# A change to a kernel

A Trainium2 kernel in raw Bass. Each change is traced through the code before it is run; then its result is given, and at the end why.

## The reference

~~~python
import numpy as np
import jax
import jax.numpy as jnp
def _softmax(x, axis=-1):
    return jax.nn.softmax(x, axis=axis)
def _gelu(x):
    return jax.nn.gelu(x, approximate=True)
def _silu(x):
    return jax.nn.silu(x)
def _sigmoid(x):
    return jax.nn.sigmoid(x)
def _layernorm(x, axis=-1, eps=1e-05):
    m = jnp.mean(x, axis=axis, keepdims=True)
    v = jnp.var(x, axis=axis, keepdims=True)
    return (x - m) / jnp.sqrt(v + eps)
def _scatter_add(tgt, idx, src, axis=0):
    return tgt.at[idx].add(src)
def _segment_sum(src, seg, n):
    return jax.ops.segment_sum(src, seg, n)
kernel_name = 'mk_seq_preln_d1_jaxref_r8_edafed'
def setup_inputs(seed: int=0):
    np.random.seed(seed)
    _w = jnp.asarray
    def _L0_attn_setup():
        import jax, jax.numpy as jnp
        import numpy as np
        B, S, HID = (2, 256, 512)
        H, P, N, G, K = (128, 64, 128, 8, 4)
        INTER = H * P
        CONV_DIM = INTER + 2 * G * N
        CHUNK = 128
        EPS = 1e-05
        DT_MIN, DT_MAX = (0.0, 100.0)
        def _segsum(a):
            c = a.shape[-1]
            s = jnp.cumsum(a, axis=-1)
            diff = s[..., :, None] - s[..., None, :]
            mask = jnp.tril(jnp.ones((c, c), dtype=bool))
            return jnp.where(mask, diff, -jnp.inf)
        key = jax.random.key(seed)
        ks = jax.random.split(key, 4)
        proj = INTER + CONV_DIM + H
        return {'x': jax.random.normal(ks[0], (B, S, HID), jnp.float32), 'in_proj_w': jax.random.normal(ks[1], (proj, HID), jnp.float32) * 0.02, 'conv_w': jax.random.normal(ks[2], (CONV_DIM, 1, K), jnp.float32) * 0.2, 'conv_b': jnp.zeros((CONV_DIM,), jnp.float32), 'dt_bias': jnp.ones((H,), jnp.float32), 'A_log': jnp.log(jnp.arange(1, H + 1, dtype=jnp.float32)), 'D': jnp.ones((H,), jnp.float32), 'norm_w': jnp.ones((INTER,), jnp.float32), 'out_proj_w': jax.random.normal(ks[3], (HID, INTER), jnp.float32) * 0.02}
    _L0_attn_in = _L0_attn_setup()
    def _L0_ffn_setup():
        import jax, jax.numpy as jnp
        import numpy as np
        B_SZ, S, D_IN, D_OUT = (4, 512, 512, 512)
        E, R = (16, 16)
        key = jax.random.key(seed)
        ks = jax.random.split(key, 6)
        x = jax.random.normal(ks[0], (B_SZ, S, D_IN), dtype=jnp.float32)
        W = jax.random.normal(ks[1], (D_OUT, D_IN), dtype=jnp.float32) * (1.0 / np.sqrt(D_IN))
        b = jax.random.normal(ks[2], (D_OUT,), dtype=jnp.float32) * 0.01
        A = jax.random.normal(ks[3], (E, R, D_IN), dtype=jnp.float32) * (1.0 / np.sqrt(D_IN))
        Bw = jax.random.normal(ks[4], (E, D_OUT, R), dtype=jnp.float32) * (1.0 / np.sqrt(R))
        probs = jax.random.uniform(ks[5], (E,), dtype=jnp.float32)
        probs = probs / jnp.sum(probs)
        return {'x': x, 'W': W, 'b': b, 'A': A, 'B': Bw, 'probs': probs}
    _L0_ffn_in = _L0_ffn_setup()
    _d = {'L0_attn_x': _L0_attn_in['x'], 'L0_attn_in_proj_w': _L0_attn_in['in_proj_w'], 'L0_attn_conv_w': _L0_attn_in['conv_w'], 'L0_attn_conv_b': _L0_attn_in['conv_b'], 'L0_attn_dt_bias': _L0_attn_in['dt_bias'], 'L0_attn_A_log': _L0_attn_in['A_log'], 'L0_attn_D': _L0_attn_in['D'], 'L0_attn_norm_w': _L0_attn_in['norm_w'], 'L0_attn_out_proj_w': _L0_attn_in['out_proj_w'], 'L0_ffn_W': _L0_ffn_in['W'], 'L0_ffn_b': _L0_ffn_in['b'], 'L0_ffn_A': _L0_ffn_in['A'], 'L0_ffn_B': _L0_ffn_in['B'], 'L0_ffn_probs': _L0_ffn_in['probs']}
    _x0 = _d['L0_attn_x']
    _d['L0_attn_x'] = jax.random.normal(jax.random.fold_in(jax.random.key(seed), 1), (2, 512, 512), dtype=_x0.dtype)
    del _x0
    return _d
def reference(L0_attn_x, L0_attn_in_proj_w, L0_attn_conv_w, L0_attn_conv_b, L0_attn_dt_bias, L0_attn_A_log, L0_attn_D, L0_attn_norm_w, L0_attn_out_proj_w, L0_ffn_W, L0_ffn_b, L0_ffn_A, L0_ffn_B, L0_ffn_probs):
    def _L0_attn_ref(x, in_proj_w, conv_w, conv_b, dt_bias, A_log, D, norm_w, out_proj_w):
        import jax, jax.numpy as jnp
        import numpy as np
        B, S, HID = (2, 256, 512)
        H, P, N, G, K = (128, 64, 128, 8, 4)
        INTER = H * P
        CONV_DIM = INTER + 2 * G * N
        CHUNK = 128
        EPS = 1e-05
        DT_MIN, DT_MAX = (0.0, 100.0)
        def _segsum(a):
            c = a.shape[-1]
            s = jnp.cumsum(a, axis=-1)
            diff = s[..., :, None] - s[..., None, :]
            mask = jnp.tril(jnp.ones((c, c), dtype=bool))
            return jnp.where(mask, diff, -jnp.inf)
        b, s, _ = x.shape
        proj = jnp.einsum('bsd,ed->bse', x, in_proj_w)
        gate = proj[..., :INTER]
        hBC = proj[..., INTER:INTER + CONV_DIM]
        dt = proj[..., INTER + CONV_DIM:]
        xc = jnp.transpose(hBC, (0, 2, 1))
        xc = jax.lax.conv_general_dilated(xc, conv_w, (1,), [(K - 1, 0)], dimension_numbers=('NCH', 'OIH', 'NCH'), feature_group_count=CONV_DIM)
        xc = xc + conv_b[None, :, None]
        hBC = jax.nn.silu(jnp.transpose(xc, (0, 2, 1)))
        hs = hBC[..., :INTER].reshape(b, s, H, P)
        Bm = hBC[..., INTER:INTER + G * N].reshape(b, s, G, N)
        Cm = hBC[..., INTER + G * N:].reshape(b, s, G, N)
        A = -jnp.exp(A_log)
        dt = jnp.clip(jax.nn.softplus(dt + dt_bias), DT_MIN, DT_MAX)
        rep = H // G
        Bh = jnp.repeat(Bm, rep, axis=2)
        Ch = jnp.repeat(Cm, rep, axis=2)
        nc = s // CHUNK
        xch = (hs * dt[..., None]).reshape(b, nc, CHUNK, H, P)
        Bc = Bh.reshape(b, nc, CHUNK, H, N)
        Cc = Ch.reshape(b, nc, CHUNK, H, N)
        A_dt = (dt * A).reshape(b, nc, CHUNK, H).transpose(0, 3, 1, 2)
        A_cum = jnp.cumsum(A_dt, axis=-1)
        L = jnp.exp(_segsum(A_dt))
        Y_diag = jnp.einsum('bzlhn,bzshn,bhzls,bzshp->bzlhp', Cc, Bc, L, xch)
        decay_states = jnp.exp(A_cum[..., -1:] - A_cum)
        states = jnp.einsum('bzlhn,bhzl,bzlhp->bzhpn', Bc, decay_states, xch)
        states_p = jnp.concatenate([jnp.zeros_like(states[:, :1]), states], axis=1)
        A_last = jnp.pad(A_cum[..., -1], ((0, 0), (0, 0), (1, 0)))
        decay_chunk = jnp.exp(_segsum(A_last))
        new_states = jnp.einsum('bhzc,bchpn->bzhpn', decay_chunk, states_p)
        prev = new_states[:, :-1]
        Y_off = jnp.einsum('bzlhn,bzhpn,bhzl->bzlhp', Cc, prev, jnp.exp(A_cum))
        Y = (Y_diag + Y_off).reshape(b, s, H, P) + hs * D[None, None, :, None]
        y = Y.reshape(b, s, INTER)
        g = y * jax.nn.silu(gate)
        gg = g.reshape(b, s, G, INTER // G)
        var = jnp.mean(gg * gg, axis=-1, keepdims=True)
        gg = gg * jax.lax.rsqrt(var + EPS)
        out = gg.reshape(b, s, INTER) * norm_w
        return jnp.einsum('bsi,oi->bso', out, out_proj_w)
    def _L0_ffn_ref(x, W, b, A, B, probs):
        import jax, jax.numpy as jnp
        import numpy as np
        B_SZ, S, D_IN, D_OUT = (4, 512, 512, 512)
        E, R = (16, 16)
        out = jnp.einsum('bsd,od->bso', x, W) + b
        h = jnp.einsum('bsd,erd->bser', x, A)
        contrib = jnp.einsum('bser,e,eor->bso', h, probs, B)
        return out + contrib
    x = L0_attn_x
    x = x + _L0_attn_ref(_layernorm(x, axis=-1), L0_attn_in_proj_w, L0_attn_conv_w, L0_attn_conv_b, L0_attn_dt_bias, L0_attn_A_log, L0_attn_D, L0_attn_norm_w, L0_attn_out_proj_w)
    x = x + _L0_ffn_ref(_layernorm(x, axis=-1), L0_ffn_W, L0_ffn_b, L0_ffn_A, L0_ffn_B, L0_ffn_probs)
    return x
_drawn_inputs = setup_inputs
def setup_inputs(seed=0):
    import zlib
    import numpy as np
    out = dict(_drawn_inputs(seed))
    spreads = {'L0_attn_conv_b': (0.0, 0.1),
     'L0_attn_dt_bias': (1.0, 0.6),
     'L0_attn_D': (1.0, 0.2),
     'L0_attn_norm_w': (1.0, 0.2)}
    factors = {'L0_attn_A_log': 8.0, 'L0_ffn_b': 8.0}
    for name, (base, spread) in spreads.items():
        noise = np.random.default_rng([zlib.crc32(name.encode()), seed]).standard_normal(out[name].shape)
        drawn = base * np.exp(spread * noise) if base else spread * noise
        out[name] = jnp.asarray(drawn.astype(out[name].dtype))
    for name, factor in factors.items():
        out[name] = (out[name] * factor).astype(out[name].dtype)
    return out
~~~

## The kernel

This version passes the check below. Parts that the changes do not touch are left out, as marked.

~~~python
from contextlib import ExitStack
import numpy as np
import concourse.bass as bass
from concourse import mybir
F32 = mybir.dt.float32
F32R = mybir.dt.float32r
ALU = mybir.AluOpType
ACT = mybir.ActivationFunctionType
BATCH, SEQ, HID = 2, 512, 512
HEADS, HEAD_DIM, STATE, GROUPS, TAPS = 128, 64, 128, 8, 4
INTER = HEADS * HEAD_DIM
P = 128
CHUNKS = SEQ // P
KT = HID // P
UNITS = INTER // GROUPS // P
PAIR = P // HEAD_DIM
GH = HEADS // GROUPS
TILES = 2 + 2 * UNITS
B_TILE, C_TILE = 4, 5
# ... lines 20 to 25 left out
RAW, SPLIT, OUT_RAW = 6, 3, 4
H_SLOTS = 4
EARLY = UNITS - 4
# ... lines 29 to 35 stand in the diff
def over_groups(eng, body):
    body(None, (0, 0, 0))
    body((0, 0, 0), (1, 1, 0))
# ... lines 39 to 44 left out
def unit(this, nxt, j):
    at = this if j < UNITS else nxt
    return None if at is None else (at[0], at[1], j % UNITS)
def build(nc, x, w_in, w_dt, conv_bc, unit_cols, dt_bias, a_log, w_out, w_dense, lora_a, lora_b, probs,
          bias, out):
    scratch = lambda name, shape: nc.dram_tensor(name, shape, F32, kind="Internal").ap()
    sums_dram = scratch("sums_dram", [STEPS * UNITS, PAIR * SEQ])
    grown_dram = scratch("grown_dram", [STEPS * UNITS, PAIR * SEQ])
# ... lines 53 to 56 left out
    x_tokens = x.rearrange("b (c p) d -> p (b c) d", p=P)
    out_tokens = out.rearrange("b (c p) d -> p (b c) d", p=P)
    with ExitStack() as ctx:
        sb = lambda name, shape, dt=F32: ctx.enter_context(nc.sbuf_tensor(name, shape, dt))
# ... lines 61 to 67 stand in the diff
                   sb("w_low", [P, SPLIT, KT, P], F32R), sb("tap_bc", [P, 2, TAPS + 1]),
                   sb("cols", [P, UNITS, TAPS + 3]), sb("hs", [P, H_SLOTS, SEQ]))
        sem = lambda name: ctx.enter_context(nc.semaphore(name))
        loads = ([sem(f"raw_in{i}") for i in range(RAW)], sem("tap_bc_in"), [sem(f"cols_in{i}") for i in range(2)],
# ... lines 72 to 84 stand in the diff
    raw_in, tap_bc_in, cols_in, stored, dense_stored = loads
    w_high_ready, w_low_ready, projected, tap0_ready, tap_chain, conv_ready = counts
    TB = BATCH * CHUNKS
    ER = lora_a.shape[0] // P
    TURNS = 4
    lora_bank = [bank[i] for i in (3, 6, 7, 3)]
    with ExitStack() as ctx:
        sb = lambda name, shape, dt=F32: ctx.enter_context(nc.sbuf_tensor(name, shape, dt))
        sem = lambda name: ctx.enter_context(nc.semaphore(name))
        sums, grown = sb("head_sums", [P, BATCH, CHUNKS * P]), sb("head_grown", [P, BATCH, CHUNKS * P])
# ... lines 95 to 109 left out
                             "decay"))
        la, lb = sb("la", [P, ER, HID]), sb("lb", [P, ER, HID])
        pr = sb("pr", [P, ER])
# ... lines 113 to 119 stand in the diff
        (wdt_ready, a_exp_ready, a_ready, dt_product, z_ready, abs_ready, exp_ready, one_ready, log_ready,
         inverse_ready, lost_ready, ratio_ready, log1p_ready, softplus_ready, dt_ready, dta_ready,
         sums_ready, grown_ready, chunk_ready,
         decay_ready) = (
            sem(n) for n in ("wdt_ready", "a_exp_ready", "a_ready", "dt_product", "z_ready", "abs_ready", "exp_ready",
# ... lines 125 to 127 left out
        table_turned, table_ready, lora_ready, lora_product, dense_ready = (
            sem(n) for n in ("table_turned", "table_ready", "lora_ready", "lora_product", "dense_ready"))
        block = ctx.enter_context(nc.Block())
        @block.sync
        def _(sp):
            for tb in range(CHUNKS):
                sp.dma_start(xt[:, tb], x_tokens[:, tb]).then_inc(x_in[tb], 16)
            sp.dma_start(wdt[:].rearrange("p k f -> p (k f)"), w_dt).then_inc(small_in, 16)
            for tb in range(CHUNKS, TB):
                sp.dma_start(xt[:, tb], x_tokens[:, tb]).then_inc(x_in[tb], 16)
            sp.dma_start(dtb[:], dt_bias).then_inc(small_in, 16)
# ... lines 139 to 142 left out
            for t in range(RAW):
                sp.dma_start(raw[:, t].rearrange("p k f -> p (k f)"), w_in[0, t]).then_inc(raw_in[t], 16)
            sp.dma_start(tap_bc[:].rearrange("p t k -> p (t k)"), conv_bc[0]).then_inc(tap_bc_in, 16)
            sp.dma_start(cols[:, 0:UNITS // 2].rearrange("p q k -> p (q k)"), unit_cols[0]).then_inc(cols_in[0], 16)
            sp.dma_start(wd[:], w_dense.rearrange("(k p) d -> p k d", p=P)).then_inc(wd_in, 16)
            sp.dma_start(mixed[:], x_tokens[:, 0:CHUNKS]).then_inc(mixed_in, 16)
            by_head = lambda t: t.rearrange("(b q) (r n) -> b (q r) n", b=BATCH, r=PAIR)
            chunk_by_head = chunk_dram.rearrange("(b g) (h c) -> b (g h) c", b=BATCH, c=CHUNKS)
            for t in range(RAW, PRELOADED):
                sp.wait_ge(w_low_ready, t + 1 - RAW)
                sp.dma_start(raw[:, t % RAW].rearrange("p k f -> p (k f)"), w_in[0, t]).then_inc(raw_in[t % RAW], 16)
            sp.wait_ge(dense_ready, KT)
            sp.dma_start(dense_dram, dense[:].rearrange("p k d -> p (k d)")).then_inc(dense_stored, 16)
            for b in range(BATCH):
                sp.wait_ge(sums_ready, b + 1)
                sp.dma_start(by_head(sums_dram)[b], sums[:, b]).then_inc(stored[b], 16)
# ... lines 159 to 165 left out
                  .then_inc(stored[b], 16)
            sp.wait_ge(mixed_in, 16)
# ... lines 168 to 186 stand in the diff
                    pe.wait_ge(low_ready, tb + 1 - TURNS)
                for k in range(KT):
                    mm = pe.transpose(bank[tb % TURNS][:, k * P:(k + 1) * P], xn[:, tb % 2, k * P:(k + 1) * P],
                                      ident[:])
                mm.then_inc(turned, 1)
            def dt_of(b):
                pe.wait_ge(low_ready, CHUNKS * (b + 1))
                for k in range(KT):
                    pe.matmul(bank[4 + b][:], wdt_high[:, k], x_high[:, b, k], start=(k == 0), stop=False)
                    pe.matmul(bank[4 + b][:], wdt_high[:, k], x_low[:, b, k], start=False, stop=False)
                    mm = pe.matmul(bank[4 + b][:], wdt_low[:, k], x_high[:, b, k], start=False, stop=(k == KT - 1))
# ... lines 198 to 238 left out
        def _(s):
            def std_of(tb):
                s.wait_ge(moments_ready, tb + 1)
                s.activation(std[:, tb:tb + 1], moments[:, tb, 1:2], ACT.Sqrt, bias=eps_col[:]).then_inc(std_ready, 1)
            def high_of(tb):
                b, c = tb // CHUNKS, tb % CHUNKS
                s.wait_ge(turned, tb + 1)
                s.activation(x_high[:, b, :, c * P:(c + 1) * P],
                             bank[tb % TURNS][:].rearrange("p (k t) -> p k t", k=KT),
                             ACT.Copy).then_inc(high_ready, 1)
            def exp_of(b):
# ... lines 250 to 252 left out
                s.activation(small[:, b], small[:, b], ACT.Exp, scale=-1.0).then_inc(exp_ready, 1)
            def log_of(b):
                s.wait_ge(one_ready, b + 1)
                s.activation(logged[:, b], one_plus[:, b], ACT.Ln).then_inc(log_ready, 1)
# ... lines 257 to 263 stand in the diff
                    std_of(tb)
                if tb >= 2:
                    high_of(tb - 2)
                if tb == 4:
                    s.wait_ge(small_in, 48)
                    s.activation(wdt_high[:], wdt[:], ACT.Copy).then_inc(wdt_ready, 1)
            s.activation(a_neg[:], alog[:], ACT.Exp).then_inc(a_exp_ready, 1)
            s.wait_ge(lora_in, 48)
            for r in range(ER):
                s.activation(lb[:, r], lb[:, r], ACT.Copy, scale=pr[:, r:r + 1]).then_inc(lora_ready, 1)
            for t in range(SPLIT):
                s.wait_ge(raw_in[t], 16)
                s.activation(w_high[:, t], raw[:, t], ACT.Copy).then_inc(w_high_ready, 1)
# ... lines 277 to 286 left out
            for b in range(BATCH):
                s.wait_ge(sums_ready, b + 1)
                s.activation(grown[:, b], sums[:, b], ACT.Exp).then_inc(grown_ready, 1)
                for c in range(CHUNKS):
                    at = slice(c * P, (c + 1) * P)
# ... lines 292 to 295 left out
                s.activation(chunk_decay[:, b], grown[:, b, P - 1::P], ACT.Copy).then_inc(chunk_ready, 1)
        @block.vector
        def _(v):
# ... lines 299 to 307 left out
            def normed(tb):
                v.wait_ge(moments_ready, tb + 1)
                v.wait_ge(rstd_ready, tb + 1)
                if tb >= 2:
                    v.wait_ge(turned, tb - 1)
                v.tensor_scalar(xn[:, tb % 2], xt[:, tb], moments[:, tb, 0:1], rstd[:, tb:tb + 1],
                                ALU.subtract, ALU.mult).then_inc(xn_ready, 1)
            def low_of(tb):
                b, c = tb // CHUNKS, tb % CHUNKS
                at = slice(c * P, (c + 1) * P)
                v.wait_ge(high_ready, tb + 1)
                v.tensor_tensor(x_low[:, b, :, at], bank[tb % TURNS][:].rearrange("p (k t) -> p k t", k=KT),
                                x_high[:, b, :, at].bitcast(F32), ALU.subtract).then_inc(low_ready, 1)
            def z_of(b):
                v.wait_ge(dt_product, b + 1)
                v.tensor_scalar(z[:, b], bank[4 + b][:], dtb[:, 0:1], None, ALU.add).then_inc(z_ready, 1)
            def one_plus_of(b):
                v.wait_ge(exp_ready, b + 1)
                v.tensor_scalar(one_plus[:, b], small[:, b], 1.0, None, ALU.add).then_inc(one_ready, 1)
            def lost_of(b):
                v.wait_ge(one_ready, b + 1)
                v.scalar_tensor_tensor(out=lost[:, b], in0=one_plus[:, b], scalar=1.0, in1=small[:, b],
                                       op0=ALU.subtract, op1=ALU.subtract).then_inc(lost_ready, 1)
            def ratio_of(b):
                v.wait_ge(lost_ready, b + 1)
                v.wait_ge(inverse_ready, b + 1)
                v.tensor_tensor(lost[:, b], lost[:, b], inverse[:, b], ALU.mult).then_inc(ratio_ready, 1)
            def log1p_of(b):
                v.wait_ge(ratio_ready, b + 1)
                v.wait_ge(log_ready, b + 1)
                v.tensor_tensor(logged[:, b], logged[:, b], lost[:, b], ALU.subtract).then_inc(log1p_ready, 1)
# ... lines 339 to 346 left out
            def dta_of(b):
                v.wait_ge(dt_ready, b + 1)
                v.tensor_scalar(dta[:, b], dt[:, b], a_neg[:, 0:1], None, ALU.mult).then_inc(dta_ready, 1)
            def sums_of(b):
                v.wait_ge(dta_ready, b + 1)
                for c in range(CHUNKS):
                    at = slice(c * P, (c + 1) * P)
# ... lines 354 to 356 left out
            def table_of(i):
                b, kind = i // 3, i % 3
                v.wait_ge(table_turned, i + 1)
                v.tensor_copy(table[:, b, :, kind].rearrange("p g (h c) -> p c g h", c=CHUNKS),
                              bank[4 + i % 2][:].rearrange("p (c g h) -> p c g h", c=CHUNKS, g=2 * GROUPS))\
                 .then_inc(table_ready, 1)
# ... lines 363 to 365 left out
            for tb in range(TB + 3):
# ... lines 367 to 376 left out
                if tb == 5:
                    v.wait_ge(wdt_ready, 1)
                    v.tensor_tensor(wdt_low[:], wdt[:], wdt_high[:].bitcast(F32), ALU.subtract).then_inc(wdt_ready, 1)
            v.wait_ge(a_exp_ready, 1)
            v.tensor_scalar(a_neg[:], a_neg[:], -1.0, None, ALU.mult).then_inc(a_ready, 1)
# ... lines 382 to 405 left out
            table_of(0)
            v.wait_ge(tap0_ready, 1)
            for i in range(1, TAPS):
                if i > 1:
                    v.wait_ge(tap_chain, i - 1)
                v.scalar_tensor_tensor(out=hs[:, 0, i:], in0=bank[0][:, 0:SEQ - i],
                                       scalar=cols[:, 0, TAPS - 1 - i:TAPS - i], in1=hs[:, 0, i:],
                                       op0=ALU.mult, op1=ALU.add)\
                 .then_inc(tap_chain if i < TAPS - 1 else conv_ready, 1)
                if i < 3:
# ... lines 416 to 422 stand in the diff
    turn_bank = bank[3]
    diag_bank = bank[4:6]
    state_bank = bank[6]
    carry_bank = bank[7]
    out_banks = (diag_bank[0], diag_bank[1], carry_bank, state_bank)
    last_out_banks = (*in_bank, turn_bank)
    xn_bank, product_bank = diag_bank, (carry_bank, state_bank)
    LATER = CHUNKS - 1
    raw, w_high, w_low, tap_bc, cols, hs = buffers
    raw_in, tap_bc_in, cols_in, tables_stored, dense_stored = loads
    w_high_ready, w_low_ready, projected, tap0_ready, tap_chain, conv_ready = counts
    with ExitStack() as ctx:
        sb = lambda name, shape, dt=F32: ctx.enter_context(nc.sbuf_tensor(name, shape, dt))
        sem = lambda name: ctx.enter_context(nc.semaphore(name))
        out_high, out_low = sb("out_high", [P, UNITS, HID], F32R), sb("out_low", [P, UNITS, HID], F32R)
        y_high, y_low = sb("y_high", [P, UNITS, SEQ], F32R), sb("y_low", [P, UNITS, SEQ], F32R)
        out_raw = sb("out_raw", [P, OUT_RAW, HID])
        sums = sb("sums", [P, 2, PAIR, CHUNKS, P])
        scores = sb("scores", [P, 2, PAIR, CHUNKS, P])
        grown = sb("grown_rows", [P, 2, LATER, P])
        gate = sb("gate", [P, H_SLOTS, SEQ])
        xdt = sb("xdt", [P, 2, CHUNKS, PAIR, HEAD_DIM])
        xdecay = sb("xdecay", [P, 2, LATER, PAIR, HEAD_DIM])
        state = sb("state", [P, LATER, PAIR, HEAD_DIM])
        y = sb("y", [P, 2, SEQ])
        squares, square_sum = sb("squares", [P, SEQ]), sb("square_sum", [P, SEQ])
        bc_conv = sb("bc_conv", [P, 2, SEQ])
        b_feat, c_feat = sb("b_feat", [P, SEQ]), sb("c_feat", [P, SEQ])
        b_tok = sb("b_tok", [P, LATER, STATE])
        bc = sb("bc", [P, CHUNKS, P])
# ... lines 453 to 455 left out
        out_raw_in = [sem(f"out_raw_in{i}") for i in range(OUT_RAW)]
        sums_in = [sem(f"sums_in{i}") for i in range(2)]
# ... lines 458 to 468 stand in the diff
        bc_silu, b_turned, b_tok_ready, bc_product, bc_ready, var_done, std_ready, rstd_ready = (
            sem(n) for n in ("bc_silu", "b_turned", "b_tok_ready", "bc_product", "bc_ready", "var_done",
                             "std_ready", "rstd_ready"))
        out_done, mixed_ready = sem("out_done"), sem("mixed_ready")
        TB = BATCH * CHUNKS
        first_mixed = raw[:, 0:CHUNKS].rearrange("p c k f -> p c (k f)")
        dense, dense_high, dense_low = x_high[:, 0].bitcast(F32), x_low[:, 0], x_high[:, 0]
        bias_row = bc_conv[:, 0]
        xa = [first_mixed[:, c] for c in range(CHUNKS)] + [mixed[:, c] for c in range(CHUNKS)]
# ... lines 478 to 481 left out
        (dense_in, bias_in, mean_ready, ln_std_ready, ln_rstd_ready, xn_ready, xt_turned, xt_high_ready, xt_ready,
         product, biased, ready, stored) = (
            sem(n) for n in ("dense_in", "bias_in", "mean_ready", "ln_std_ready", "ln_rstd_ready", "xn_ready2",
                             "xt_turned", "xt_high_ready", "xt_ready",
                             "product", "biased", "result_ready", "stored2"))
        stats_link, dense_high_ready, dense_low_ready = (
            sem(n) for n in ("stats_link", "dense_high_ready", "dense_low_ready"))
        block = ctx.enter_context(nc.Block())
        def tiles_of(this, nxt, j, bc=True):
# ... lines 491 to 500 left out
        DT, SUMS, DECAY = range(3)
        def table_of(kind, q):
            return tables[:, q // HALF, kind, PAIR * (q % HALF):PAIR * (q % HALF + 1)]
        @block.sync
        def _(sp):
# ... lines 506 to 509 left out
            def load_tables(step, g, b, half):
# ... lines 511 to 517 left out
                at = slice(half * GH // 2, (half + 1) * GH // 2)
# ... lines 519 to 521 left out
            def body(this, nxt):
                for j in range(UNITS):
# ... lines 524 to 562 left out
                    if j == 3 and this is not None:
                        reached(sp, conv_ready, (step - 1) * CONVS + CONV_OF[C_TILE] + 1)
                        sp.dma_start(tap_bc[:].rearrange("p t k -> p (t k)"), conv_bc[g]).then_inc(tap_bc_in, 16)
                if nxt is not None and isinstance(nxt[0], int) and nxt[0] == GROUPS:
                    sp.wait_ge(mixed_ready, CHUNKS * GROUPS)
                    sp.dma_start(mixed_dram, mixed[:].rearrange("p c d -> p (c d)")).then_inc(mixed_store, 16)
                    sp.wait_ge(mixed_store, 16)
                    sp.dma_start(mixed[:], x_tokens[:, CHUNKS:]).then_inc(mixed_load, 16)
# ... lines 571 to 583 left out
        def _(pe):
# ... lines 585 to 623 left out
            def out_product(this, nxt, c, units=range(UNITS)):
                step, to = this[0], (last_out_banks if nxt is None else out_banks)[c]
                for q in units:
# ... lines 627 to 629 left out
                    at = slice(c * P, (c + 1) * P)
# ... lines 631 to 635 left out
            def body(this, nxt):
                for j in range(UNITS):
                    now, ahead, second = (unit(this, nxt, j + i) for i in range(3))
# ... lines 639 to 672 left out
                    if ahead:
                        u, s = ahead[0] * UNITS + ahead[2], ahead[2] % H_SLOTS
                        pe.wait_ge(hs_ready, u + 1)
                        reached(pe, xdt_ready, u)
                        if ahead[2] == 1:
                            pe.wait_ge(bc_ready, ahead[0] + 1)
                        for c in range(CHUNKS):
                            mm = pe.transpose(turn_bank[:, c * P:(c + 1) * P], hs[:, s, c * P:(c + 1) * P], ident[:])
                        mm.then_inc(turned, 1)
# ... lines 682 to 703 left out
                if nxt is not None:
                    pe.wait_ge(bc_silu, 2 * nxt[0] + 2)
                    pe.wait_ge(xdt_ready, nxt[0] * UNITS + 1)
# ... lines 707 to 715 left out
                if nxt is not None:
                    pe.wait_ge(b_tok_ready, nxt[0] + 1)
                    for c in range(CHUNKS):
                        at = slice(c * P, (c + 1) * P)
                        mm = pe.matmul(turn_bank[:, at], b_feat[:, at], c_feat[:, at], start=True, stop=True)
                    mm.then_inc(bc_product, 1)
# ... lines 722 to 736 left out
        def _(s):
# ... lines 738 to 743 left out
            def high_part(step, t):
# ... lines 745 to 749 left out
                s.activation(w_high[:, t % SPLIT], raw[:, t % RAW], ACT.Copy).then_inc(w_high_ready, 1)
            def finish(step, q):
# ... lines 752 to 754 left out
                s.activation(y_high[:, q], y[:, q % 2], ACT.Copy, scale=norm_col[:, q:q + 1]).then_inc(y_high_ready, 1)
# ... lines 756 to 761 left out
            def norm_std(b):
                s.wait_ge(mean_ready, b + 1)
                at = slice(b * CHUNKS, (b + 1) * CHUNKS)
                s.activation(std[:, at], moments[:, at, 1], ACT.Sqrt, bias=eps_col[:]).then_inc(ln_std_ready, 1)
            def body(this, nxt):
                for j in range(UNITS):
                    now, ahead, second = (unit(this, nxt, j + i) for i in range(3))
# ... lines 769 to 771 left out
                    if now:
# ... lines 773 to 780 left out
                        s.activation(out_high[:, j], out_raw[:, j % OUT_RAW], ACT.Copy).then_inc(out_high_ready, 1)
# ... lines 782 to 785 left out
                        reached(s, skip_added, step * UNITS + q - 3)
                        tap0(step, X_TILE[q], hs[:, q % H_SLOTS], cols[:, q])
                    for step, g, t in splits[1:]:
# ... lines 789 to 795 stand in the diff
                    if second:
                        step, g, q = second
                        s.wait_ge(conv_ready, step * CONVS + CONV_OF[X_TILE[q]] + 1)
                        s.activation(hs[:, q % H_SLOTS], hs[:, q % H_SLOTS], ACT.Silu).then_inc(hs_ready, 1)
                        s.wait_ge(projected, step * TILES + X_TILE[q] + 2)
                        reached(s, y_ready, step * UNITS + q - 3)
                        s.activation(gate[:, q % H_SLOTS], in_bank[(X_TILE[q] + 1) % 3][:], ACT.Silu)\
                         .then_inc(gate_ready, 1)
                if nxt is None:
                    s.wait_ge(dense_in, 16)
                    for k in range(KT):
                        s.activation(dense_high[:, k], dense[:, k], ACT.Copy).then_inc(dense_high_ready, 1)
# ... lines 808 to 812 left out
                if nxt is not None:
# ... lines 814 to 821 left out
                    s.activation(b_tok[:].rearrange("p c n -> p (c n)"), turn_bank[:, 0:LATER * P], ACT.Copy)\
                     .then_inc(b_tok_ready, 1)
                if nxt is None:
                    norm_std(0)
                if this is not None:
# ... lines 827 to 835 stand in the diff
                    norm_std(1)
                s.wait_ge(xt_turned, tb + 1)
                if tb >= 2:
                    s.wait_ge(product, tb - 1)
                s.activation(xt_high[:, tb % 2].rearrange("p k t -> p (k t)"), xn_bank[tb % 2][:], ACT.Copy)\
                 .then_inc(xt_high_ready, 1)
        @block.vector
        def _(v):
            def tap(i, step, t, dst, tap):
# ... lines 845 to 851 left out
                v.scalar_tensor_tensor(out=dst[:, i:], in0=in_bank[t % 3][:, 0:SEQ - i],
                                       scalar=tap[:, TAPS - 1 - i:TAPS - i], in1=dst[:, i:],
                                       op0=ALU.mult, op1=ALU.add).then_inc(tap_chain if i < TAPS - 1 else conv_ready, 1)
            def y_low_part(step, q):
                v.wait_ge(y_high_ready, step * UNITS + q + 1)
                v.scalar_tensor_tensor(out=y_low[:, q], in0=y[:, q % 2], scalar=norm_col[:, q:q + 1],
                                       in1=y_high[:, q].bitcast(F32), op0=ALU.mult, op1=ALU.subtract)\
                 .then_inc(y_low_ready, 1)
            def score(step, q):
                v.wait_ge(exp_ready, step * UNITS + q + 1)
                at = scores[:, q % 2].rearrange("p r c l -> p r (c l)")
                v.tensor_tensor(at, at, bc[:].rearrange("p c l -> p (c l)").unsqueeze(1).to_broadcast([P, PAIR, SEQ]),
                                ALU.mult).then_inc(scores_ready, 1)
            def carry(step, q):
                u = step * UNITS + q
                v.wait_ge(carried, u + 1)
                v.wait_ge(grown_in[q % 2], 32 * (step * (UNITS // 2) + q // 2 + 1))
                rows = grown[:, q % 2].rearrange("p c l -> p (c l)")
                v.tensor_tensor(rows, carry_bank[:, 0:LATER * P], rows, ALU.mult).then_inc(carry_scaled, 1)
# ... lines 871 to 873 left out
            def carried_state(c, step, q):
                u = step * UNITS + q
                if c == 0:
                    v.wait_ge(states_added, u + 1)
                    reached(v, carried, u)
                    v.tensor_copy(state[:, 0].rearrange("p r d -> p (r d)"), state_bank[:, 0:P])\
                     .then_inc(state_link, 1)
                    return
                v.wait_ge(state_link, u * (LATER - 1) + c)
                for r in range(PAIR):
                    at = c * P + r * HEAD_DIM
# ... lines 885 to 887 left out
                op.then_inc(state_link if c < LATER - 1 else state_ready, 1)
            def norm_stats(b):
# ... lines 890 to 893 left out
                at = range(b * CHUNKS, (b + 1) * CHUNKS)
# ... lines 895 to 901 left out
            def norm_stats_end(b):
                at = slice(b * CHUNKS, (b + 1) * CHUNKS)
                v.wait_ge(ln_std_ready, b + 1)
                v.reciprocal(rstd[:, at], std[:, at]).then_inc(ln_rstd_ready, 1)
            def normed(tb):
# ... lines 907 to 911 left out
                v.tensor_scalar(xn[:, tb % 2], xa[tb], moments[:, tb, 0:1], rstd[:, tb:tb + 1],
                                ALU.subtract, ALU.mult).then_inc(xn_ready, 1)
            def low_of(tb):
                v.wait_ge(xt_high_ready, tb + 1)
                v.tensor_tensor(xt_low[:, tb % 2].rearrange("p k t -> p (k t)"), xn_bank[tb % 2][:],
                                xt_high[:, tb % 2].rearrange("p k t -> p (k t)").bitcast(F32), ALU.subtract)\
# ... lines 918 to 922 left out
            def body(this, nxt):
                for j in range(UNITS):
                    now, ahead, second = (unit(this, nxt, j + i) for i in range(3))
                    if ahead:
                        step, g, q = ahead
                        if q % HALF == 0:
# ... lines 929 to 939 stand in the diff
                        y_low_part(now[0], j - 2)
                    if now and j % HALF == 0:
# ... lines 942 to 948 left out
                    if now:
                        step, g, _ = now
                        u = step * UNITS + j
                        v.wait_ge(diag_done, u + 1)
                        reached(v, squared, u - 1)
                        v.scalar_tensor_tensor(out=y[:, j % 2], in0=hs[:, j % H_SLOTS], scalar=d_col[:, j:j + 1],
                                               in1=diag_bank[j % 2][:], op0=ALU.mult, op1=ALU.add)\
                         .then_inc(skip_added, 1)
                    if ahead and j < UNITS - 1:
                        step, g, q = ahead
                        v.wait_ge(bc_ready, step + 1)
                        score(step, q)
                    if ahead:
                        step, g, q = ahead
                        v.wait_ge(turned, step * UNITS + q + 1)
                        reached(v, xdecay_ready, step * UNITS + q - 1)
                        col = table_of(DT, q).rearrange("p r c -> p c r")
                        v.tensor_tensor(xdt[:, q % 2], turn_bank[:].rearrange("p (c r d) -> p c r d", c=CHUNKS, r=PAIR),
                                        col.unsqueeze(3).to_broadcast([P, CHUNKS, PAIR, HEAD_DIM]), ALU.mult)\
                         .then_inc(xdt_ready, 1)
                def add_out(c):
                    to = (last_out_banks if nxt is None else out_banks)[c]
                    v.wait_ge(out_done, this[0] * CHUNKS + c + 1)
                    v.scalar_tensor_tensor(out=mixed[:, c], in0=to[:], scalar=g_rstd[:, c:c + 1],
                                           in1=mixed[:, c], op0=ALU.mult, op1=ALU.add).then_inc(mixed_ready, 1)
# ... lines 974 to 989 left out
                if this is not None:
# ... lines 991 to 994 left out
                    if isinstance(this[0], int) and this[0] == GROUPS:
                        v.wait_ge(mixed_load, 16)
# ... lines 997 to 1002 stand in the diff
                    add_out(2)
                    if nxt is None:
# ... lines 1005 to 1021 left out
        def _(pool):
            def low_part(step, t):
# ... lines 1024 to 1027 left out
                pool.tensor_tensor(w_low[:, t % SPLIT], raw[:, t % RAW], w_high[:, t % SPLIT].bitcast(F32),
                                   ALU.subtract).then_inc(w_low_ready, 1)
# ... lines 1030 to 1033 left out
            def gated(step, q):
                u = step * UNITS + q
                pool.wait_ge(y_sum, u + 1)
                pool.wait_ge(gate_ready, u + 1)
                pool.tensor_tensor(y[:, q % 2], y[:, q % 2], gate[:, q % H_SLOTS], ALU.mult).then_inc(y_ready, 1)
            def body(this, nxt):
# ... lines 1040 to 1054 stand in the diff
                        low_part(step, t)
                    if now:
                        pool.wait_ge(out_high_ready, now[0] * UNITS + j + 1)
                        pool.tensor_tensor(out_low[:, j], out_raw[:, j % OUT_RAW], out_high[:, j].bitcast(F32),
                                           ALU.subtract).then_inc(out_low_ready, 1)
                    if now and j > 1:
                        add_squares(now[0], j - 1)
                    if ahead:
                        step, g, q = ahead
                        pool.wait_ge(xdt_ready, step * UNITS + q + 1)
                        reached(pool, states_added, step * UNITS + q - 1)
                        col = table_of(DECAY, q)[:, :, 0:LATER].rearrange("p r c -> p c r")
                        pool.tensor_tensor(xdecay[:, q % 2], xdt[:, q % 2, 0:LATER],
                                           col.unsqueeze(3).to_broadcast([P, LATER, PAIR, HEAD_DIM]), ALU.mult)\
                            .then_inc(xdecay_ready, 1)
# ... lines 1070 to 1085 left out
def kernel(**inputs):
# ... lines 1087 to 1095 left out
    w_in = np.concatenate([units[:, :B_TILE], rest[:GROUPS, None], rest[GROUPS:2 * GROUPS, None], units[:, B_TILE:]], 1)
# ... lines 1097 to 1101 left out
    conv_bc = np.stack([taps[nx:nx + GROUPS], taps[nx + GROUPS:]], 2).reshape(GROUPS, P, -1)
# ... lines 1103 to 1119 left out
~~~

## The check

Each version is built for the chip and then run in the instruction-level simulator with its race detector on. The run must end, and the outputs must be finite and agree with the reference within bounds. A version can fail by a data race, a semaphore race, a deadlock, NaN or inf, wrong values, a read of memory that it has not written, or a refusal by the build. The simulator fills memory that was never written with NaN and refuses most reads of bytes that still belong to an earlier tile.

## Change 1, to the kernel above

~~~diff
--- before.py
+++ after.py
@@ -29,7 +29,6 @@
 PROJECTED = 3
 PRELOADED = RAW + SPLIT
 TABLE_STORES = 16 * 4
-MASKED = -1e30
 def reached(eng, semaphore, value):
     if not isinstance(value, int) or value > 0:
         eng.wait_ge(semaphore, value)
@@ -61,7 +60,7 @@
         bank = [ctx.enter_context(nc.psum_tensor(f"bank{i}", [P, 512], F32)) for i in range(8)]
         x_high, x_low = sb("x_high", [P, BATCH, KT, SEQ], F32R), sb("x_low", [P, BATCH, KT, SEQ], F32R)
         mixed = sb("mixed", [P, CHUNKS, HID])
-        ident = sb("ident", [P, P])
+        ident, causal = sb("ident", [P, P]), sb("causal", [P, P])
         mean_col = sb("mean_col", [P, 2])
         eps_col = sb("eps_col", [P, 1])
         buffers = (sb("raw", [P, RAW, KT, P]), sb("w_high", [P, SPLIT, KT, P], F32R),
@@ -72,13 +71,13 @@
                  [sem(f"stored{b}") for b in range(BATCH)], sem("dense_stored"))
         counts = tuple(sem(n) for n in ("w_high_ready", "w_low_ready", "projected", "tap0_ready", "tap_chain",
                                         "conv_ready"))
-        prologue(nc, bank, x_high, x_low, mixed, ident, mean_col, eps_col, buffers, loads, counts, x_tokens, w_dt,
+        prologue(nc, bank, x_high, x_low, mixed, ident, causal, mean_col, eps_col, buffers, loads, counts, x_tokens, w_dt,
                  dt_bias, a_log, w_dense, lora_a, lora_b, probs, w_in, conv_bc, unit_cols, dense_dram,
                  sums_dram, grown_dram, table_dram, chunk_dram)
-        mixer(nc, bank, x_high, x_low, mixed, ident, mean_col, eps_col, buffers, loads, counts, x_tokens, w_in,
+        mixer(nc, bank, x_high, x_low, mixed, ident, causal, mean_col, eps_col, buffers, loads, counts, x_tokens, w_in,
               conv_bc, unit_cols, w_out, bias, dense_dram, sums_dram, grown_dram, table_dram, chunk_dram,
               mixed_dram, out_tokens)
-def prologue(nc, bank, x_high, x_low, mixed, ident, mean_col, eps_col, buffers, loads, counts, x_tokens, w_dt, dt_bias,
+def prologue(nc, bank, x_high, x_low, mixed, ident, causal, mean_col, eps_col, buffers, loads, counts, x_tokens, w_dt, dt_bias,
              a_log, w_dense, lora_a, lora_b, probs, w_in, conv_bc, unit_cols, dense_dram, sums_dram, grown_dram,
              table_dram, chunk_dram):
     raw, w_high, w_low, tap_bc, cols, hs = buffers
@@ -113,7 +112,7 @@
         wd = sb("wd", [P, KT, HID])
         x_in = [sem(f"x_in{tb}") for tb in range(TB)]
         small_in, lora_in, wd_in, mixed_in = sem("small_in"), sem("lora_in"), sem("wd_in"), sem("mixed_in")
-        ident_ready = sem("ident_ready")
+        ident_ready, causal_ready = sem("ident_ready"), sem("causal_ready")
         stats_ready, moments_ready, std_ready, rstd_ready, xn_ready, turned, high_ready, low_ready = (
             sem(n) for n in ("stats_ready", "moments_ready", "std_ready", "rstd_ready", "xn_ready", "turned",
                              "high_ready", "low_ready"))
@@ -168,19 +167,22 @@
         @block.gpsimd
         def _(pool):
             pool.memset(ident[:], 0.0).then_inc(ident_ready, 1)
+            pool.memset(causal[:], 1.0).then_inc(ident_ready, 1)
             pool.memset(mean_col[:], 1.0 / (INTER // GROUPS)).then_inc(ident_ready, 1)
             pool.memset(eps_col[:], NORM_EPS).then_inc(ident_ready, 1)
             pool.memset(ones[:], 1.0).then_inc(ident_ready, 1)
-            pool.wait_ge(ident_ready, 1)
+            pool.wait_ge(ident_ready, 2)
             pool.affine_select(out=ident[:], in_=ident[:], compare_op=ALU.not_equal, fill=1.0, base=0,
                                pattern=[[-1, P]], channel_multiplier=1).then_inc(ident_ready, 1)
+            pool.affine_select(out=causal[:], in_=causal[:], compare_op=ALU.is_ge, fill=0.0, base=0,
+                               pattern=[[1, P]], channel_multiplier=-1).then_inc(causal_ready, 1)
             for t in range(SPLIT):
                 pool.wait_ge(w_high_ready, t + 1)
                 pool.tensor_tensor(w_low[:, t], raw[:, t], w_high[:, t].bitcast(F32), ALU.subtract)\
                     .then_inc(w_low_ready, 1)
         @block.tensor
         def _(pe):
-            pe.wait_ge(ident_ready, 5)
+            pe.wait_ge(ident_ready, 6)
             def turn_x(tb):
                 pe.wait_ge(xn_ready, tb + 1)
                 if tb >= TURNS:
@@ -257,7 +259,7 @@
             def inverse_of(b):
                 s.wait_ge(log_ready, b + 1)
                 s.activation(inverse[:, b], logged[:, b], ACT.Exp, scale=-1.0).then_inc(inverse_ready, 1)
-            s.wait_ge(ident_ready, 5)
+            s.wait_ge(ident_ready, 6)
             s.activation(warm[:], eps_col[:], ACT.Sqrt)
             for tb in range(TB + 2):
                 if tb < TB:
@@ -416,7 +418,8 @@
                     table_of(i)
             for i in range(3, 6):
                 table_of(i)
-def mixer(nc, bank, x_high, x_low, mixed, ident, mean_col, eps_col, buffers, loads, counts, x_tokens, w_in, conv_bc,
+            v.wait_ge(causal_ready, 1)
+def mixer(nc, bank, x_high, x_low, mixed, ident, causal, mean_col, eps_col, buffers, loads, counts, x_tokens, w_in, conv_bc,
           unit_cols, w_out, bias, dense_dram, sums_dram, grown_dram, table_dram, chunk_dram, mixed_dram,
           out_tokens):
     in_bank = bank[0:3]
@@ -458,11 +461,11 @@
         grown_in = [sem(f"grown_in{i}") for i in range(2)]
         tables_in, chunk_in = ([sem(f"{n}{i}") for i in range(2)] for n in ("tables_in", "chunk_in"))
         mixed_store, mixed_load = sem("mixed_store"), sem("mixed_load")
-        (gate_ready, hs_ready, turned, xdt_ready, xdecay_ready, diff_ready, masked, exp_ready, scores_ready,
+        (gate_ready, hs_ready, turned, xdt_ready, xdecay_ready, diff_ready, exp_ready, scores_ready,
          diag_done, states_added, state_link, state_ready, carried, skip_added, carry_scaled, y_sum, y_ready,
          y_high_ready, y_low_ready, squared, out_high_ready, out_low_ready) = (
             sem(n) for n in ("gate_ready", "hs_ready", "turned", "xdt_ready", "xdecay_ready", "diff_ready",
-                             "masked", "exp_ready", "scores_ready", "diag_done", "states_added", "state_link",
+                             "exp_ready", "scores_ready", "diag_done", "states_added", "state_link",
                              "state_ready", "carried", "skip_added", "carry_scaled", "y_sum", "y_ready",
                              "y_high_ready", "y_low_ready", "squared", "out_high_ready", "out_low_ready"))
         square_added = sem("square_added")
@@ -789,7 +792,7 @@
                         high_part(step, t)
                     if ahead:
                         step, g, q = ahead
-                        s.wait_ge(masked, step * UNITS + q + 1)
+                        s.wait_ge(diff_ready, step * UNITS + q + 1)
                         s.activation(scores[:, q % 2], scores[:, q % 2], ACT.Exp).then_inc(exp_ready, 1)
                     if now and j > 0:
                         finish(now[0], j - 1)
@@ -827,9 +830,6 @@
                     s.wait_ge(var_done, this[0] + 1)
                     s.activation(g_std[:], state_bank[:, 0:2 * CHUNKS:2], ACT.Sqrt, bias=eps_col[:])\
                      .then_inc(std_ready, 1)
-                if nxt is not None:
-                    s.wait_ge(bc_product, nxt[0] + 1)
-                    s.activation(bc[:].rearrange("p c l -> p (c l)"), turn_bank[:], ACT.Copy).then_inc(bc_ready, 1)
             over_groups(s, body)
             for tb in range(TB):
                 if tb == 3:
@@ -929,11 +929,12 @@
                             v.wait_ge(tables_in[q // HALF], 16 * (step + 1))
                         v.wait_ge(sums_in[q % 2], 16 * (step * (UNITS // 2) + q // 2 + 1))
                         reached(v, diag_done, step * UNITS + q - 1)
-                        col = table_of(SUMS, q).rearrange("p r c -> p (r c)")
-                        v.tensor_tensor(scores[:, q % 2].rearrange("p r c l -> p (r c) l"),
-                                        sums[:, q % 2].rearrange("p r c l -> p (r c) l"),
-                                        col.unsqueeze(2).to_broadcast([P, PAIR * CHUNKS, P]), ALU.subtract)\
-                         .then_inc(diff_ready, 1)
+                        col = table_of(SUMS, q)
+                        for r in range(PAIR):
+                            for c in range(CHUNKS):
+                                op = v.tensor_scalar(scores[:, q % 2, r, c], sums[:, q % 2, r, c], col[:, r, c:c + 1],
+                                                     0.0, ALU.subtract, ALU.min)
+                        op.then_inc(diff_ready, 1)
                     if now and j > 0:
                         carry(now[0], j - 1)
                     if now and j > 1:
@@ -997,6 +998,10 @@
                     add_out(0)
                     add_out(1)
                 if nxt is not None:
+                    v.wait_ge(bc_product, nxt[0] + 1)
+                    v.tensor_tensor(bc[:], turn_bank[:].rearrange("p (c l) -> p c l", c=CHUNKS),
+                                    causal[:].unsqueeze(1).to_broadcast([P, CHUNKS, P]), ALU.mult)\
+                     .then_inc(bc_ready, 1)
                     v.wait_ge(bc_ready, nxt[0] + 1)
                     score(nxt[0], 0)
                 if this is not None:
@@ -1040,15 +1045,8 @@
                 for j in range(UNITS):
                     now, ahead = unit(this, nxt, j), unit(this, nxt, j + 1)
                     splits = splits_of(this, nxt, j)
-                    if ahead:
-                        pool.wait_ge(diff_ready, ahead[0] * UNITS + ahead[2] + 1)
                     for step, g, t in splits[:1]:
                         low_part(step, t)
-                    if ahead:
-                        at = scores[:, ahead[2] % 2].rearrange("p r c l -> p (r c) l")
-                        pool.affine_select(out=at, in_=at, compare_op=ALU.is_ge, fill=MASKED, base=0,
-                                           pattern=[[0, PAIR * CHUNKS], [1, P]], channel_multiplier=-1)\
-                            .then_inc(masked, 1)
                     if now and j > 0:
                         gated(now[0], j - 1)
                     for step, g, t in splits[1:]:
~~~

### Trace

1. The diff, hunk by hunk.
 - `MASKED` goes.
 - `causal` [P, P] is allocated beside `ident` (512 bytes a partition) and passed to both functions.
 - Semaphore `causal_ready` is added.
 - Pool gains `memset(causal, 1.0)` and an `affine_select` on it. Its own wait rises from 1 to 2, and PE's and ACT's `ident_ready` waits from 5 to 6.
 - The prologue's vector program ends with `v.wait_ge(causal_ready, 1)`.
 - Semaphore `masked` goes. ACT's exp waits on `diff_ready` instead.
 - ACT's copy `turn_bank` -> `bc` goes, with its wait on `bc_product`.
 - The single subtract into `scores` becomes eight `tensor_scalar` (subtract, min 0).
 - DVE writes `bc = turn_bank * causal` and increments `bc_ready`.
 - Pool loses its `diff_ready` wait and the mask.

2. Prologue counts. `ident_ready` is raised by the memsets of ident, causal, mean_col, eps_col and ones (5), then by the ident select (6). Could `pool.wait_ge(ident_ready, 2)` pass before `causal` is filled? The Trainium skill's TensorE page describes GpSimd as strict FIFO per Q7, and its GPSIMD reference says an instruction completes only when all eight cores are done. The first two increments therefore belong to ident and causal. Each select also reads exactly the partitions it writes, so no core reads another core's partitions. PE and ACT wait for 6, which is the full total.

3. Does `causal` reach DVE in the mixer? The select writes it and increments `causal_ready` once. DVE waits for 1 on its last prologue line, before its mixer program. It is allocated in the outer stack of `build`, like `ident`, so prologue buffers released between the two blocks cannot alias it. Nobody else writes it.

4. Space. UNITS = 8.
 - Outer: x_high and x_low 32768, mixed 8192, ident 512, small columns 12, raw 12288, w_high and w_low 12288, tap_bc and cols 264, hs 8192. Sum 74516.
 - Printed mixer: out_high/low 32768, y_high/low 32768, out_raw 8192, sums 8192, scores 8192, grown 3072, gate 8192, xdt 4096, xdecay 3072, state 1536, y 4096, squares pair 4096, bc_conv 4096, feats 4096, b_tok 1536, bc 2048. Sum 130048.
 - Total 204564, plus 512 = 205076, against about 212992. That leaves 7916 bytes for the omitted allocations; `tables` is about 2*3*16*4*4 = 1536 if laid out as its slices suggest. The exact total cannot be formed, and the growth is 512 bytes.

5. Mask algebra. The old select kept entries where `l - s >= 0` (channel_multiplier -1, pattern [1, P]). The new one uses the same condition on a tile of ones with fill 0. On kept entries the cumulative sum is non-increasing, since `a_neg` is negative and dt non-negative, so diff <= 0 and min 0 leaves it alone. On dropped entries diff may be enormous, the more so because `A_log` is scaled by 8. Would exp overflow and give inf * 0 = NaN? The `ALU.min` with 0.0 caps the argument, so exp yields at most 1, and 1 * 0 = 0. Printed readers of `bc` are only `score`, so masking it harms nothing else.

6. Operands of the eight ops. `col` is [P, PAIR, CHUNKS], so `col[:, r, c:c + 1]` is [P, 1]. `scores[:, q % 2, r, c]` and `sums[...]` are [P, 128]. For r, c = 0,0; 0,3; 1,3 the slices tile all 1024 columns. All operands are fp32 in SBUF. One pointer scalar and one immediate share the instruction; the DVE pages allow a scalar operand of either kind.

7. Only the last op increments `diff_ready`. Can ACT read an earlier slice too soon? VectorE is strict FIFO by the skill's PSUM page, and `diff_ready` rises on the eighth op, after the seven before it. The eight outputs are disjoint and none reads another's output, so no same-engine read-after-write arises. The count per unit stays 1: unit u gives u + 1, as ACT waits.

8. Slot reuse of `scores`. For step 1, q = 3 (u = 11), DVE waits `diag_done` >= 10, which covers u = 9, the last user of slot 1. For q = 0 of the next step, the wait covers its q = 6. DVE's later `score` waits `exp_ready`, which now follows `diff_ready` directly. Pool no longer touches the slot.

9. The `bc` write. Inputs are `turn_bank` (one PSUM operand) and `causal` broadcast to [P, 4, 128]; output is `bc` in SBUF. It waits `bc_product` >= nxt[0] + 1, raised by the last of four matmuls, which PE finishes in order. Reuse of `bc`: its last reader is score(step, 7) on DVE. DVE's unit 7 `skip_added` has waited for `diag_done` of that unit, whose diagonal product consumes those scores. The read after the write is closed by `v.wait_ge(bc_ready, nxt[0] + 1)` before `score(nxt[0], 0)`.

10. `turn_bank` reuse. The next transpose, for ahead q = 1, has `pe.wait_ge(bc_ready, ahead[0] + 1)`, now meaning DVE's read is over. ACT's `b_tok` read precedes the product through `b_tok_ready`. Output products in a non-final group use banks 4, 5, 7 and 6, so bank 3 has no concurrent user.

11. Deadlock. Does DVE now block where it did not? Before, at the same point it waited `bc_ready`, which itself needed `bc_product`. The new wait is a subset of that. In the first body (this = None), PE needs `xdt_ready` >= 1, raised at j = 7, then `b_tok_ready` from ACT. PE's omitted tail could only matter if it waited on `bc_ready` ahead of the first output products; no printed line does.

12. Waits lost on ACT. `bc_product` formerly protected `b_feat` and `c_feat` against the next silu. Those writes need the next step's tiles projected, issued by PE after bc_product and finished in order. The next exp also waits a `diff_ready` that DVE posts after its bc_product wait. Writes to `out_high` at j = 0 come before that, and their guard is omitted; bc_product never covered output products issued after it.

13. Waits lost on Pool. `diff_ready` also paced it. `xdecay` still waits `xdt_ready` and `states_added`; its `tables` read follows DVE's `tables_in` wait through `xdt_ready`. `gated` waits `y_sum` and `gate_ready`; `out_low` waits `out_high_ready`. `low_part` and `add_squares` have omitted waits.

14. Weighing. No printed line fails. The riskiest new access is DVE's rewrite of `bc` out of `turn_bank`, closed by `bc_product` before it, `diag_done` for its old readers, and `bc_ready` for PE. Residual risk lies in omitted guards that may have leaned on a removed wait. The forecast is a pass.

Verdict before the run: it passes the check (chance of passing: 89 in 100).

### Result

The version passed the check. It also gave the right result on a Trainium2 chip.

## Why change 1 passed

A near version produced NaN or inf:

~~~text
NonfiniteError: dt.float32@scores_set:[[2048, 128], [1, 1024]]_acted has 41555 nonfinite elements, 31.703948974609375%
~~~

From that version to this one:

~~~diff
--- before.py
+++ after.py
@@ -861,8 +861,6 @@
                 v.wait_ge(exp_ready, step * UNITS + q + 1)
                 at = scores[:, q % 2].rearrange("p r c l -> p r (c l)")
-                v.scalar_tensor_tensor(
-                    out=at, in0=at, scalar=1.0,
-                    in1=bc[:].rearrange("p c l -> p (c l)").unsqueeze(1).to_broadcast([P, PAIR, SEQ]),
-                    op0=ALU.min, op1=ALU.mult).then_inc(scores_ready, 1)
+                v.tensor_tensor(at, at, bc[:].rearrange("p c l -> p (c l)").unsqueeze(1).to_broadcast([P, PAIR, SEQ]),
+                                ALU.mult).then_inc(scores_ready, 1)
             def carry(step, q):
                 u = step * UNITS + q
@@ -932,9 +930,10 @@
                         v.wait_ge(sums_in[q % 2], 16 * (step * (UNITS // 2) + q // 2 + 1))
                         reached(v, diag_done, step * UNITS + q - 1)
-                        col = table_of(SUMS, q).rearrange("p r c -> p (r c)")
-                        v.tensor_tensor(scores[:, q % 2].rearrange("p r c l -> p (r c) l"),
-                                        sums[:, q % 2].rearrange("p r c l -> p (r c) l"),
-                                        col.unsqueeze(2).to_broadcast([P, PAIR * CHUNKS, P]), ALU.subtract)\
-                         .then_inc(diff_ready, 1)
+                        col = table_of(SUMS, q)
+                        for r in range(PAIR):
+                            for c in range(CHUNKS):
+                                op = v.tensor_scalar(scores[:, q % 2, r, c], sums[:, q % 2, r, c], col[:, r, c:c + 1],
+                                                     0.0, ALU.subtract, ALU.min)
+                        op.then_inc(diff_ready, 1)
                     if now and j > 0:
                         carry(now[0], j - 1)
~~~

The old kernel filled the entries to be dropped with `MASKED` before the exponential. The new one masks afterwards, by multiplying with a `bc` that `causal` has zeroed. The exponential therefore also sees the entries that the mask should drop. There `sums` minus the table column is positive, and it can be large, the more so because the check scales `A_log` by 8.

The line that keeps this right is the `tensor_scalar` with `0.0, ALU.subtract, ALU.min`. It caps the argument at 0 before `ACT.Exp`, so each result is at most 1 and the later product with zero is zero. Kept entries have a difference of at most 0, so the cap leaves them alone.

The near version subtracted without a cap and applied `op0=ALU.min` with `scalar=1.0` only after the exponential. The message names the `scores` tensor with the suffix `_acted`, likely the output of `ACT.Exp`, with 41555 nonfinite elements. That is 31.70 percent of 128 × 1024 = 131072. A later minimum could bring inf down to 1, but the overflow had already been written.

The check lists NaN or inf as a failure, and the message shows that the simulator applies this to the `scores` tensor, which is not an output of the kernel. The near version was stopped there; its final output and its behaviour on a chip are not run.

The trace in hindsight. The forecast was right, and step 5 decided it: "The `ALU.min` with 0.0 caps the argument", which is what the near version lacked at that point. Steps 7 to 10 close the real ordering risks, and the byte sums of step 4 recount to 204564 and 205076.

One side figure in step 4 is false: "2*3*16*4*4 = 1536 if laid out as its slices suggest". The slices index `q // HALF` and then `PAIR * (q % HALF)`, and each half holds `GH // 2` = 8 heads, giving 2*3*8*4*4 = 768 bytes. Nothing rested on it.

Steps 11 to 13 rested partly on left-out lines: PE's tail, the place of the next projections, and the waits in `low_part` and `add_squares`. The passing build settles the space doubt; the simulator run settles the deadlock and guard doubts for the simulator, and the chip gave a right result.

To carry over. When a causal mask moves from before an exponential to a multiplication after it, check that the argument of every entry to be dropped is bounded before the exponential, because a clamp on the result comes after the overflow has been written.
